# A change to a kernel

A Trainium2 kernel in Tile for eight cores. Each change is traced through the code before it is run; then its result is given, and at the end why.

## The reference

~~~python
import numpy as np
import jax
import jax.numpy as jnp
def _softmax(x, axis=-1):
    return jax.nn.softmax(x, axis=axis)
def _gelu(x):
    return jax.nn.gelu(x, approximate=True)
def _silu(x):
    return jax.nn.silu(x)
def _sigmoid(x):
    return jax.nn.sigmoid(x)
def _layernorm(x, axis=-1, eps=1e-05):
    m = jnp.mean(x, axis=axis, keepdims=True)
    v = jnp.var(x, axis=axis, keepdims=True)
    return (x - m) / jnp.sqrt(v + eps)
def _scatter_add(tgt, idx, src, axis=0):
    return tgt.at[idx].add(src)
def _segment_sum(src, seg, n):
    return jax.ops.segment_sum(src, seg, n)
kernel_name = 'mk_flamingo_gated_d1_seqx_r4_c4e83a'
def setup_float32(seed: int=0):
    np.random.seed(seed)
    _w = jnp.asarray
    def _rec_inputs():
        import jax
        import jax.numpy as jnp
        _rk = jax.random.key(0)
        x = 7.22e-05 + 1 * jax.random.normal(jax.random.fold_in(_rk, 1), (8, 512, 256), jnp.float32)
        _lenS = 512 - jax.random.randint(jax.random.fold_in(_rk, 7), (8,), 0, max(1, 512 // 4) + 1, jnp.int32)
        _lenS2 = 512 - jax.random.randint(jax.random.fold_in(_rk, 8), (8,), 0, max(1, 512 // 4) + 1, jnp.int32)
        _ctx_1024P = jax.random.normal(jax.random.fold_in(_rk, 11), (8, 16, 256), jnp.float32)
        _ctx_1024c = jax.random.dirichlet(jax.random.fold_in(_rk, 511), 0.3 * jnp.ones((16,), jnp.float32), (8, 512))
        _ctx_1024t = jnp.einsum('bsk,bkd->bsd', _ctx_1024c, _ctx_1024P)
        _ctx_1024t = _ctx_1024t * jax.lax.rsqrt(jnp.mean(jnp.square(_ctx_1024t)) + 1e-12) * 0.953939
        ctx_1024 = 4.13588e-05 + 0.999923 * (_ctx_1024t + 0.3 * jax.random.normal(jax.random.fold_in(_rk, 611), (8, 512, 256), jnp.float32))
        _g = jax.random.normal(jax.random.fold_in(_rk, 9001), (2, 1), jnp.float32)
        _g = jnp.sign(_g) * jnp.maximum(jnp.abs(_g), 1.0) + (_g == 0) * 1.0
        g_xattn = _g[0]
        g_ffn = _g[1]
        return (x, ctx_1024, g_xattn, g_ffn)
    x, ctx_1024, g_xattn, g_ffn = _rec_inputs()
    def _L0_xattn_setup():
        import jax, jax.numpy as jnp
        import numpy as np
        D_EMB = 256
        N_HEADS = 16
        D_K = D_EMB // N_HEADS
        B, L = (4, 512)
        key = jax.random.key(0)
        kx, kc, kq, kk, kv, ko = jax.random.split(key, 6)
        bound = float(np.sqrt(3.0 / D_EMB))
        uni = lambda k: jax.random.uniform(k, (D_EMB, D_EMB), jnp.float32, -bound, bound)
        return {'x': jax.random.normal(kx, (B, L, D_EMB), jnp.float32), 'context': jax.random.normal(kc, (B, L, D_EMB), jnp.float32), 'Wq': uni(kq), 'Wk': uni(kk), 'Wv': uni(kv), 'Wo': uni(ko)}
    _L0_xattn_all = _L0_xattn_setup()
    _L0_xattn_in = {k: v for k, v in _L0_xattn_all.items() if k in ('Wq', 'Wk', 'Wv', 'Wo')}
    del _L0_xattn_all
    def _L0_ffn_setup():
        import jax, jax.numpy as jnp
        import numpy as np
        H = 256
        I = 256
        E = 8
        key = jax.random.key(0)
        ks = jax.random.split(key, 8)
        s = 0.02
        x = jax.random.normal(ks[0], (4, 512, H), dtype=jnp.float32)
        Wg = jax.random.normal(ks[1], (H, E), dtype=jnp.float32) * s
        bg = jnp.zeros((E,), dtype=jnp.float32)
        W1 = jax.random.normal(ks[2], (E, H, I), dtype=jnp.float32) * s
        b1 = jnp.zeros((E, I), dtype=jnp.float32)
        W2 = jax.random.normal(ks[3], (E, I, H), dtype=jnp.float32) * s
        b2 = jnp.zeros((E, H), dtype=jnp.float32)
        return {'x': x, 'Wg': Wg, 'bg': bg, 'W1': W1, 'b1': b1, 'W2': W2, 'b2': b2}
    _L0_ffn_all = _L0_ffn_setup()
    _L0_ffn_in = {k: v for k, v in _L0_ffn_all.items() if k in ('Wg', 'bg', 'W1', 'b1', 'W2', 'b2')}
    del _L0_ffn_all
    return {'x': x, 'ctx_1024': ctx_1024, 'g_xattn': g_xattn, 'g_ffn': g_ffn, 'L0_xattn_Wq': _L0_xattn_in['Wq'], 'L0_xattn_Wk': _L0_xattn_in['Wk'], 'L0_xattn_Wv': _L0_xattn_in['Wv'], 'L0_xattn_Wo': _L0_xattn_in['Wo'], 'L0_ffn_Wg': _L0_ffn_in['Wg'], 'L0_ffn_bg': _L0_ffn_in['bg'], 'L0_ffn_W1': _L0_ffn_in['W1'], 'L0_ffn_b1': _L0_ffn_in['b1'], 'L0_ffn_W2': _L0_ffn_in['W2'], 'L0_ffn_b2': _L0_ffn_in['b2']}
def reference_float32(x, ctx_1024, g_xattn, g_ffn, L0_xattn_Wq, L0_xattn_Wk, L0_xattn_Wv, L0_xattn_Wo, L0_ffn_Wg, L0_ffn_bg, L0_ffn_W1, L0_ffn_b1, L0_ffn_W2, L0_ffn_b2):
    import jax
    import jax.numpy as jnp
    def _L0_xattn_ref(x, context, Wq, Wk, Wv, Wo):
        import jax, jax.numpy as jnp
        import numpy as np
        D_EMB = 256
        N_HEADS = 16
        D_K = D_EMB // N_HEADS
        B, L = (4, 512)
        b, length, d = x.shape
        Q = (x @ Wq.T).reshape(b, length, N_HEADS, D_K).swapaxes(-2, -1)
        K = (context @ Wk.T).reshape(b, length, N_HEADS, D_K).swapaxes(-2, -1)
        V = (context @ Wv.T).reshape(b, length, N_HEADS, D_K).swapaxes(-2, -1)
        qk = jnp.einsum('blih,bljh->blij', Q, K) / jnp.sqrt(jnp.asarray(D_K, x.dtype))
        attn = jax.nn.softmax(qk, axis=-1)
        valued = jnp.einsum('blij,bljh->blih', attn, V)
        concat = valued.swapaxes(-2, -1).reshape(b, length, d)
        return concat @ Wo.T
    def _L0_ffn_ref(x, Wg, bg, W1, b1, W2, b2):
        import jax, jax.numpy as jnp
        import numpy as np
        H = 256
        I = 256
        E = 8
        B, S, Hd = x.shape
        xf = x.reshape(-1, Hd)
        logits = xf @ Wg + bg
        gates = jax.nn.softmax(logits, axis=-1)
        idx = jnp.argmax(gates, axis=-1)
        h = jax.nn.gelu(jnp.einsum('th,ehi->tei', xf, W1) + b1, approximate=False)
        y = jnp.einsum('tei,eih->teh', h, W2) + b2
        out = jnp.take_along_axis(y, idx[:, None, None], axis=1)[:, 0, :]
        return out.reshape(B, S, Hd)
    x = x + jnp.tanh(g_xattn[0]) * _L0_xattn_ref(_layernorm(x, axis=-1), ctx_1024, L0_xattn_Wq, L0_xattn_Wk, L0_xattn_Wv, L0_xattn_Wo)
    x = x + jnp.tanh(g_ffn[0]) * _L0_ffn_ref(_layernorm(x, axis=-1), L0_ffn_Wg, L0_ffn_bg, L0_ffn_W1, L0_ffn_b1, L0_ffn_W2, L0_ffn_b2)
    return x
_drawn_inputs = setup_float32
def setup_float32(seed=0):
    import zlib
    import numpy as np
    out = dict(_drawn_inputs(seed))
    spreads = {'L0_ffn_bg': (0.0, 0.1), 'L0_ffn_b1': (0.0, 0.493), 'L0_ffn_b2': (0.0, 0.1)}
    factors = {}
    for name, (base, spread) in spreads.items():
        noise = np.random.default_rng([zlib.crc32(name.encode()), seed]).standard_normal(out[name].shape)
        drawn = base * np.exp(spread * noise) if base else spread * noise
        out[name] = jnp.asarray(drawn.astype(out[name].dtype))
    for name, factor in factors.items():
        out[name] = (out[name] * factor).astype(out[name].dtype)
    return out
def setup_inputs():
    return {k: jnp.asarray(v).astype(jnp.bfloat16) for k, v in setup_float32(0).items()}
def reference(**inputs):
    out = reference_float32(**{k: v.astype(jnp.float32) for k, v in inputs.items()})
    return jax.tree.map(lambda v: v.astype(jnp.bfloat16), out)
~~~

## The kernel

This version passes the check below. Lines that stand in the diff are not repeated here, as marked.

~~~python
from concourse import bass, mybir
from concourse.masks import make_identity
BF = mybir.dt.bfloat16
F32 = mybir.dt.float32
U32 = mybir.dt.uint32
# ... lines 6 to 226 stand in the diff
~~~

## The check

Each version is built for the chip and then run in the instruction-level simulator with its race detector on. The run must end, and the outputs must be finite and agree with the reference within bounds. A version can fail by a data race, a semaphore race, a deadlock, NaN or inf, wrong values, a read of memory that it has not written, or a refusal by the build. The simulator fills memory that was never written with NaN and refuses most reads of bytes that still belong to an earlier tile. Tile gives a tile its slot at its first write; tiles of one tag take their slots in the order in which the code first writes them, while other ready work may be reordered; a deadlock over slots is found when the kernel is built.

## Change 1, to the kernel above

~~~diff
--- before.py
+++ after.py
@@ -6,221 +6,408 @@
 ACT = mybir.ActivationFunctionType
 ALU = mybir.AluOpType
 AX = mybir.AxisListType
+ET = mybir.EngineType
 NT = 4
 G8 = [list(range(8))]
+PSUM_BUFS = {"tr": 1, "mm": 3, "z": 2, "x1": 2}
+LAG = 200
+TILE_PRIO = 4000
 def input_shard_spec():
     b = ("core_a", "core_b", "hbm")
     return {"x": (b, None, None), "ctx_1024": (b, None, None)}
+class Plan:
+    def __init__(self):
+        self.ops = {}
+    def add(self, name, eng, dur, deps, emit, alloc=None, free=(), tile=0, tab=None, after=0.0, bonus=0):
+        self.ops[name] = dict(
+            name=name, eng=eng, dur=dur, deps=list(deps), emit=emit, alloc=alloc, free=list(free),
+            tile=tile, tab=tab, after=after, bonus=bonus)
+    def schedule(self):
+        ops = self.ops
+        users = {n: [] for n in ops}
+        for o in ops.values():
+            for d in o["deps"]:
+                users[d].append(o["name"])
+        cp = {}
+        def path(n):
+            if n not in cp:
+                cp[n] = ops[n]["dur"] + max((path(u) + LAG for u in users[n]), default=0)
+            return cp[n]
+        for n in ops:
+            path(n)
+        prio = {n: cp[n] + (NT - o["tile"]) * TILE_PRIO + o["bonus"] for n, o in ops.items()}
+        end, start = {}, {}
+        free_at = {}
+        slots = {t: [0.0] * b for t, b in PSUM_BUFS.items()}
+        held = {}
+        table = None
+        todo = set(ops)
+        while todo:
+            best = None
+            for n in todo:
+                o = ops[n]
+                if any(d not in end for d in o["deps"]):
+                    continue
+                if o["alloc"] and not slots[o["alloc"][0]]:
+                    continue
+                t = max(free_at.get(o["eng"], 0.0), o["after"])
+                for d in o["deps"]:
+                    t = max(t, end[d] + (60 if ops[d]["eng"] == o["eng"] else LAG))
+                if o["alloc"]:
+                    t = max(t, min(slots[o["alloc"][0]]) + LAG)
+                key = (t - min(prio[n], 1e9) * 0.0, -prio[n])
+                if best is None or (t < best[0] - 1e-9) or (abs(t - best[0]) < 1e-9 and prio[n] > best[2]):
+                    best = (t, n, prio[n])
+            assert best, sorted(todo)
+            t, n, _ = best
+            o = ops[n]
+            for m in todo:
+                q = ops[m]
+                if q["eng"] != o["eng"] or prio[m] <= prio[n] or any(d not in end for d in q["deps"]):
+                    continue
+                if q["alloc"] and not slots[q["alloc"][0]]:
+                    continue
+                tm = max(free_at.get(q["eng"], 0.0), q["after"])
+                for d in q["deps"]:
+                    tm = max(tm, end[d] + (60 if ops[d]["eng"] == q["eng"] else LAG))
+                if q["alloc"]:
+                    tm = max(tm, min(slots[q["alloc"][0]]) + LAG)
+                if tm < t + min(o["dur"], 300) and prio[m] > prio[n]:
+                    if tm <= t + 150:
+                        n, t = m, tm
+                        o = ops[n]
+            dur = o["dur"]
+            if o["tab"] and o["tab"] != table:
+                dur += 1283
+                table = o["tab"]
+            if o["alloc"]:
+                tag, key = o["alloc"]
+                s = slots[tag]
+                s.remove(min(s))
+                held[key] = tag
+            start[n], end[n] = t, t + dur
+            free_at[o["eng"]] = t + dur
+            for key in o["free"]:
+                slots[held.pop(key)].append(end[n])
+            todo.remove(n)
+        self.start, self.end = start, end
+        return sorted(ops, key=lambda n: (start[n], end[n]))
+    def emit(self):
+        for n in self.schedule():
+            self.ops[n]["emit"]()
 def kernel(tc, ins, outs):
     nc = tc.nc
-    out = outs[0]
     with (
         tc.tile_pool(name="const", bufs=1) as cp,
-        tc.tile_pool(name="work", bufs=2) as wp,
-        tc.tile_pool(name="big", bufs=2) as bp,
-        tc.tile_pool(name="tr", bufs=2, space=bass.MemoryType.PSUM) as ptr,
-        tc.tile_pool(name="mm", bufs=4, space=bass.MemoryType.PSUM) as pmm,
-        tc.tile_pool(name="acc", bufs=2, space=bass.MemoryType.PSUM) as pacc,
+        tc.tile_pool(name="tr", bufs=PSUM_BUFS["tr"], space=bass.MemoryType.PSUM) as ptr,
+        tc.tile_pool(name="mm", bufs=PSUM_BUFS["mm"], space=bass.MemoryType.PSUM) as pmm,
+        tc.tile_pool(name="z", bufs=PSUM_BUFS["z"], space=bass.MemoryType.PSUM) as pz,
+        tc.tile_pool(name="x1", bufs=PSUM_BUFS["x1"], space=bass.MemoryType.PSUM) as px,
     ):
         every = [cp.tile([128, 8, 256], BF, name=f"every{t}") for t in range(NT)]
         with tc.collective(replica_groups=G8, shared_outs=[e[:] for e in every], sems=NT) as cc:
-            body(tc, nc, ins, out, cp, wp, bp, ptr, pmm, pacc, every, cc)
-def body(tc, nc, ins, out, cp, wp, bp, ptr, pmm, pacc, every, cc):
-    x_sb = cp.tile([128, NT, 256], BF, name="x_sb")
-    c_sb = cp.tile([128, NT, 256], BF, name="c_sb")
-    wn = {}
-    nc.sync.dma_start(out=x_sb[:], in_=ins["x"][0].rearrange("(p t) d -> p t d", t=NT))
-    nc.scalar.dma_start(out=c_sb[:], in_=ins["ctx_1024"][0].rearrange("(p t) d -> p t d", t=NT))
-    for i, w in enumerate(("Wq", "Wk", "Wv", "Wo")):
-        wn[w] = cp.tile([128, 2, 256], BF, name=f"n{w}")
-        eng = nc.sync if i % 2 == 0 else nc.scalar
-        eng.dma_start(out=wn[w][:], in_=ins["L0_xattn_" + w].rearrange("(c p) d -> p c d", p=128))
-    gx = cp.tile([128, 1], BF, name="gx")
-    gf = cp.tile([128, 1], BF, name="gf")
-    nc.gpsimd.dma_start(out=gx[:], in_=ins["g_xattn"][:].partition_broadcast(128))
-    nc.gpsimd.dma_start(out=gf[:], in_=ins["g_ffn"][:].partition_broadcast(128))
-    wg = cp.tile([128, 2, 8], BF, name="wg")
-    nc.sync.dma_start(out=wg[:], in_=ins["L0_ffn_Wg"].rearrange("(k p) e -> p k e", p=128))
-    bg = cp.tile([1, 8], BF, name="bg")
-    nc.scalar.dma_start(out=bg[:], in_=ins["L0_ffn_bg"][:].unsqueeze(0))
-    b1 = cp.tile([8, 256], BF, name="b1")
-    nc.sync.dma_start(out=b1[:], in_=ins["L0_ffn_b1"][:, :])
-    b2 = cp.tile([8, 256], BF, name="b2")
-    nc.scalar.dma_start(out=b2[:], in_=ins["L0_ffn_b2"][:, :])
-    w1 = cp.tile([128, 16, 256], BF, name="w1")
-    w2 = cp.tile([128, 16, 256], BF, name="w2")
-    nc.sync.dma_start(out=w1[:], in_=ins["L0_ffn_W1"].rearrange("e (k p) i -> p (e k) i", p=128))
-    nc.scalar.dma_start(out=w2[:], in_=ins["L0_ffn_W2"].rearrange("e (k p) i -> p (e k) i", p=128))
-    ident = cp.tile([128, 128], BF, name="ident")
-    make_identity(nc, ident[:])
-    ones = cp.tile([1, 128], BF, name="ones")
-    nc.gpsimd.memset(ones[:], 1.0)
-    iota8 = cp.tile([128, 8], F32, name="iota8")
-    nc.gpsimd.iota(iota8[:], [[1, 8]], base=0, channel_multiplier=0, allow_small_or_imprecise_dtypes=True)
-    tgx = cp.tile([128, 1], F32, name="tgx")
-    tgf = cp.tile([128, 1], F32, name="tgf")
-    nc.scalar.activation(tgx[:], gx[:], ACT.Tanh)
-    nc.scalar.activation(tgf[:], gf[:], ACT.Tanh)
-    mhalf = cp.tile([128, 1], F32, name="mhalf")
-    nc.gpsimd.memset(mhalf[:], -0.5)
-    wqkT = cp.tile([128, 2, 512], BF, name="wqkT")
-    wvT = cp.tile([128, 2, 256], BF, name="wvT")
-    woT = cp.tile([128, 2, 256], BF, name="woT")
+            with tc.manual_schedule(engines={ET.PE, ET.Activation, ET.DVE, ET.Pool, ET.SP}):
+                body(tc, nc, ins, outs[0], cp, dict(tr=ptr, mm=pmm, z=pz, x1=px), every, cc)
+def body(tc, nc, ins, out, cp, psum, every, cc):
+    P = Plan()
+    S = {}
+    def sb(name, shape, dt=BF):
+        S[name] = cp.tile(shape, dt, name=name)
+        return S[name]
+    def ps(tag, key, shape, dt=F32):
+        S[key] = psum[tag].tile(shape, dt, tag=tag, name=key)
+        return S[key]
+    V, A, PE, G = nc.vector, nc.scalar, nc.tensor, nc.gpsimd
+    x_sb = sb("x_sb", [128, NT, 256])
+    c_sb = sb("c_sb", [128, NT, 256])
+    xs = ins["x"][0].rearrange("(p t) d -> p t d", t=NT)
+    cs = ins["ctx_1024"][0].rearrange("(p t) d -> p t d", t=NT)
+    wn = {w: sb("n" + w, [128, 2, 256]) for w in ("Wq", "Wk", "Wv", "Wo")}
+    gx, gf = sb("gx", [128, 1]), sb("gf", [128, 1])
+    wg = sb("wg", [128, 2, 8])
+    bg = sb("bg", [1, 8])
+    b1 = sb("b1", [4, 4, 128])
+    b2 = sb("b2", [8, 256])
+    w1 = sb("w1", [128, 16, 256])
+    w2 = sb("w2", [128, 16, 256])
+    ident = sb("ident", [128, 128])
+    ones = sb("ones", [1, 128])
+    delta = sb("delta", [4, 4, 128])
+    iota8 = sb("iota8", [128, 8], F32)
+    mhalf = sb("mhalf", [128, 1], F32)
+    warm = sb("warm", [128, 512])
+    wqkT = sb("wqkT", [128, 2, 512])
+    wvT = sb("wvT", [128, 2, 256])
+    woT = sb("woT", [128, 2, 256])
+    tgx, tgf = sb("tgx", [128, 1], F32), sb("tgf", [128, 1], F32)
+    b2s = sb("b2s", [8, 256])
+    def wnat(w):
+        return ins["L0_xattn_" + w].rearrange("(c p) d -> p c d", p=128)
+    def dma(name, eng, dst, src, at):
+        e = {"sp": nc.sync, "act": nc.scalar, "pool": nc.gpsimd}[eng]
+        P.add(name, "dma_" + eng, 50, [], lambda: e.dma_start(out=dst, in_=src), bonus=1e6 - at)
+        P.add(name + ".in", "virt_" + name, 0, [name], lambda: None, after=at)
+    dma("d.x0", "sp", x_sb[:, 0, :], xs[:, 0, :], 2600)
+    dma("d.wq", "act", wn["Wq"][:], wnat("Wq"), 3000)
+    dma("d.c0", "sp", c_sb[:, 0, :], cs[:, 0, :], 3200)
+    dma("d.wk", "act", wn["Wk"][:], wnat("Wk"), 3600)
+    dma("d.wv", "sp", wn["Wv"][:], wnat("Wv"), 4000)
+    dma("d.x", "act", x_sb[:, 1:NT, :], xs[:, 1:NT, :], 4600)
+    dma("d.c", "sp", c_sb[:, 1:NT, :], cs[:, 1:NT, :], 5200)
+    dma("d.gx", "act", gx[:], ins["g_xattn"][:].partition_broadcast(128), 5250)
+    dma("d.wo", "sp", wn["Wo"][:], wnat("Wo"), 5600)
+    dma("d.gf", "act", gf[:], ins["g_ffn"][:].partition_broadcast(128), 5700)
+    dma("d.wg", "sp", wg[:], ins["L0_ffn_Wg"].rearrange("(k p) e -> p k e", p=128), 5900)
+    dma("d.bg", "act", bg[:], ins["L0_ffn_bg"][:].unsqueeze(0), 6000)
+    dma("d.b1", "sp", b1[:], ins["L0_ffn_b1"].rearrange("(b e) (c i) -> (e c) b i", b=4, c=2), 6100)
+    dma("d.b2", "sp", b2[:], ins["L0_ffn_b2"][:, :], 6200)
+    dma("d.w1", "sp", w1[:], ins["L0_ffn_W1"].rearrange("e (k p) i -> p (e k) i", p=128), 9500)
+    dma("d.w2", "sp", w2[:], ins["L0_ffn_W2"].rearrange("e (k p) i -> p (e k) i", p=128), 12700)
+    P.add("c.warm", "dve", 150, [], lambda: V.memset(warm[:], 0.0), bonus=1e6)
+    P.add("c.ident", "pool", 600, [], lambda: make_identity(nc, ident[:]), bonus=1e6)
+    def c_delta():
+        G.memset(delta[:], 1.0)
+        G.affine_select(out=delta[:], in_=delta[:], pattern=[[-1, 4], [0, 128]], compare_op=ALU.is_equal,
+                        fill=0.0, base=0, channel_multiplier=1)
+    P.add("c.delta", "pool", 700, ["c.ident"], c_delta)
+    P.add("c.misc", "pool", 200, ["c.ident"], lambda: (
+        G.memset(mhalf[:], -0.5), G.memset(ones[:], 1.0),
+        G.iota(iota8[:], [[1, 8]], base=0, channel_multiplier=0, allow_small_or_imprecise_dtypes=True)), bonus=1e5)
+    def warmup():
+        wps = ps("z", "warm_ps", [128, 512])
+        for _ in range(6):
+            PE.matmul(wps[:], lhsT=warm[:, 0:128], rhs=warm[:], start=True, stop=True)
+    P.add("c.warmup", "pe", 2400, ["c.warm"], warmup, alloc=("z", "warm_ps"), free=["warm_ps"], bonus=1e6)
+    P.add("c.tgx", "act", 100, ["d.gx.in"], lambda: A.activation(tgx[:], gx[:], ACT.Tanh), tab="exp")
+    P.add("c.tgf", "act", 100, ["d.gf.in"], lambda: A.activation(tgf[:], gf[:], ACT.Tanh), tab="exp")
+    P.add("c.b2s", "dve", 200, ["d.b2.in", "c.tgf"],
+          lambda: V.tensor_scalar(b2s[:], b2[:], tgf[0:8, :], None, op0=ALU.mult))
     for w in ("Wq", "Wk", "Wv", "Wo"):
-        for k in range(2):
-            pt = ptr.tile([128, 2, 128], BF, tag="tr")
-            for c in range(2):
-                nc.tensor.transpose(pt[:, c, :], wn[w][:, c, k * 128:(k + 1) * 128], ident[:])
+        key = "wt" + w
+        def tr(w=w, key=key):
+            pt = ps("tr", key, [128, 2, 256], BF)
+            for k in range(2):
+                for c in range(2):
+                    PE.transpose(pt[:, k, c * 128:(c + 1) * 128], wn[w][:, c, k * 128:(k + 1) * 128], ident[:])
+        P.add(key, "pe", 300, [f"d.{w.lower()}.in", "c.ident"], tr, alloc=("tr", key))
+        def ev(w=w, key=key):
+            pt = S[key]
             if w in ("Wq", "Wk"):
                 off = 0 if w == "Wq" else 256
-                dst = wqkT[:, k, off:off + 256].rearrange("p (i h) -> p h i", h=16)
-                src = pt[:].rearrange("p c (h i) -> p (c h) i", i=16)
+                dst = wqkT[:, :, off:off + 256].rearrange("p k (i h) -> p k h i", h=16)
+                src = pt[:].rearrange("p k (h i) -> p k h i", i=16)
                 if w == "Wq":
-                    nc.scalar.activation(dst, src, ACT.Copy, scale=0.25)
+                    A.activation(dst, src, ACT.Copy, scale=0.25)
                 else:
-                    nc.vector.tensor_copy(dst, src)
+                    V.tensor_copy(dst, src)
             elif w == "Wv":
-                nc.scalar.copy(wvT[:, k, :], pt[:].rearrange("p c o -> p (c o)"))
+                A.copy(wvT[:], pt[:])
             else:
-                nc.scalar.activation(woT[:, k, :], pt[:].rearrange("p c o -> p (c o)"), ACT.Copy, scale=tgx[:])
-    b2s = cp.tile([8, 256], BF, name="b2s")
-    nc.gpsimd.tensor_scalar(b2s[:], b2[:], tgf[0:8, :], None, op0=ALU.mult)
-    def rstd_of(mv):
-        r = wp.tile([128, 1], F32, tag="rstd", bufs=4)
-        ve = wp.tile([128, 1], F32, tag="ve", bufs=4)
-        nc.gpsimd.tensor_scalar(ve[:], mv[:, 1:2], 1e-5, None, op0=ALU.add)
-        nc.gpsimd.tensor_tensor(r[:], ve[:], mhalf[:], op=ALU.pow)
+                A.activation(woT[:], pt[:], ACT.Copy, scale=tgx[:])
+        P.add(key + ".e", "dve" if w == "Wk" else "act", 600 if w in ("Wk", "Wo") else 478,
+              [key] + (["c.tgx"] if w == "Wo" else []), ev, free=[key])
+    def rstd(t, tag, deps, bonus=0):
+        ve, r, mv = sb(f"ve{tag}{t}", [128, 1], F32), sb(f"r{tag}{t}", [128, 1], F32), S[f"mv{tag}{t}"]
+        P.add(f"{tag}ve{t}", "dve", 70, deps,
+              lambda: V.tensor_scalar(ve[:], mv[:, 1:2], 1e-5, None, op0=ALU.add), tile=t)
+        P.add(f"{tag}r{t}", "pool", 505, [f"{tag}ve{t}", "c.misc"],
+              lambda: G.tensor_tensor(r[:], ve[:], mhalf[:], op=ALU.pow), tile=t)
         return r
     for t in range(NT):
+        add = lambda name, eng, dur, deps, emit, t=t, **kw: P.add(f"{name}{t}", eng, dur, deps, emit, tile=t, **kw)
+        n = lambda *names, t=t: [f"{m}{t}" for m in names]
+        xd = ["d.x0.in"] if t == 0 else ["d.x.in"]
+        cd = ["d.c0.in"] if t == 0 else ["d.c.in"]
         xt = x_sb[:, t, :]
-        st = wp.tile([128, 6], F32, tag="st")
-        mv = wp.tile([128, 2], F32, tag="mv")
-        nc.vector.bn_stats(st[:], xt)
-        nc.vector.bn_aggr(mv[:], st[:])
-        r = rstd_of(mv)
-        xn = wp.tile([128, 256], BF, tag="xn")
-        nc.vector.tensor_scalar(xn[:], xt, mv[:, 0:1], r[:], op0=ALU.subtract, op1=ALU.mult)
-        pt = ptr.tile([128, 4, 128], BF, tag="tr")
-        for k in range(2):
-            nc.tensor.transpose(pt[:, k, :], xn[:, k * 128:(k + 1) * 128], ident[:])
-            nc.tensor.transpose(pt[:, 2 + k, :], c_sb[:, t, k * 128:(k + 1) * 128], ident[:])
-        xcT = wp.tile([128, 4, 128], BF, tag="xcT")
-        nc.scalar.copy(xcT[:], pt[:])
-        qk_ps = pmm.tile([128, 512], F32, tag="mm")
-        for k in range(2):
-            nc.tensor.matmul(qk_ps[:, 0:256], lhsT=xcT[:, k, :], rhs=wqkT[:, k, 0:256], start=k == 0, stop=k == 1)
-        for k in range(2):
-            nc.tensor.matmul(qk_ps[:, 256:512], lhsT=xcT[:, 2 + k, :], rhs=wqkT[:, k, 256:512], start=k == 0, stop=k == 1)
-        v_ps = pmm.tile([128, 256], F32, tag="mm")
-        for k in range(2):
-            nc.tensor.matmul(v_ps[:], lhsT=xcT[:, 2 + k, :], rhs=wvT[:, k, :], start=k == 0, stop=k == 1)
-        qk = wp.tile([128, 512], BF, tag="qk")
-        nc.scalar.copy(qk[:], qk_ps[:])
-        v = wp.tile([128, 256], BF, tag="v")
-        nc.scalar.copy(v[:], v_ps[:])
-        p1 = bp.tile([128, 16, 16, 16], BF, tag="prod")
-        q3 = qk[:, 0:256].rearrange("p (i h) -> p i h", h=16)
-        k3 = qk[:, 256:512].rearrange("p (j h) -> p j h", h=16)
-        sh = [128, 16, 16, 16]
-        nc.vector.tensor_tensor(
-            p1[:], q3.unsqueeze(2).to_broadcast(sh), k3.unsqueeze(1).to_broadcast(sh), op=ALU.mult)
-        s_ps = pmm.tile([128, 16, 16], F32, tag="mm")
-        for h in range(16):
-            nc.tensor.matmul(s_ps[:], lhsT=ident[:], rhs=p1[:, :, :, h], start=h == 0, stop=h == 15)
-        nmx = wp.tile([128, 16], BF, tag="nmx")
-        nc.vector.tensor_reduce(nmx[:], s_ps[:], axis=AX.X, op=ALU.max, negate=True)
-        nc.tensor.matmul(s_ps[:], lhsT=ident[:], rhs=nmx[:].unsqueeze(2).to_broadcast([128, 16, 16]),
-                         start=False, stop=True, skip_group_check=True)
-        e = wp.tile([128, 16, 16], BF, tag="e")
-        nc.scalar.activation(e[:], s_ps[:], ACT.Exp)
-        p2 = bp.tile([128, 16, 16, 16], BF, tag="prod")
+        st, mv = sb(f"sta{t}", [128, 6], F32), sb(f"mva{t}", [128, 2], F32)
+        xn, xT, cT = sb(f"xn{t}", [128, 256]), sb(f"xT{t}", [128, 2, 128]), sb(f"cT{t}", [128, 2, 128])
+        q, k_, v = sb(f"q{t}", [128, 256]), sb(f"k{t}", [128, 256]), sb(f"v{t}", [128, 256])
+        add("ast", "dve", 335, xd, lambda st=st, xt=xt: V.bn_stats(st[:], xt))
+        add("amv", "dve", 75, n("ast"), lambda st=st, mv=mv: V.bn_aggr(mv[:], st[:]))
+        r = rstd(t, "a", n("amv"))
+        if t == 0:
+            add("axn", "dve", 200, n("amv"), lambda xn=xn, xt=xt, mv=mv: V.tensor_scalar(
+                xn[:], xt, mv[:, 0:1], None, op0=ALU.subtract))
+        else:
+            add("axn", "dve", 256, n("amv", "ar"), lambda xn=xn, xt=xt, mv=mv, r=r: V.tensor_scalar(
+                xn[:], xt, mv[:, 0:1], r[:], op0=ALU.subtract, op1=ALU.mult))
+        def ctr(t=t):
+            pt = ps("tr", f"ctp{t}", [128, 2, 128], BF)
+            for k in range(2):
+                PE.transpose(pt[:, k, :], c_sb[:, t, k * 128:(k + 1) * 128], ident[:])
+        add("ctr", "pe", 160, cd + ["c.ident"], ctr, alloc=("tr", f"ctp{t}"))
+        add("cte", "act", 264, n("ctr"), lambda t=t, cT=cT: A.copy(cT[:], S[f"ctp{t}"][:]), free=[f"ctp{t}"])
+        def xtr(t=t, xn=xn):
+            pt = ps("tr", f"xtp{t}", [128, 2, 128], BF)
+            for k in range(2):
+                PE.transpose(pt[:, k, :], xn[:, k * 128:(k + 1) * 128], ident[:])
+        add("xtr", "pe", 160, n("axn"), xtr, alloc=("tr", f"xtp{t}"))
+        add("xte", "act", 264, n("xtr"), lambda t=t, xT=xT: A.copy(xT[:], S[f"xtp{t}"][:]), free=[f"xtp{t}"])
+        def qkmm(t=t, xT=xT, cT=cT):
+            p = ps("mm", f"qkp{t}", [128, 512])
+            for k in range(2):
+                PE.matmul(p[:, 0:256], lhsT=xT[:, k, :], rhs=wqkT[:, k, 0:256], start=k == 0, stop=k == 1)
+            for k in range(2):
+                PE.matmul(p[:, 256:512], lhsT=cT[:, k, :], rhs=wqkT[:, k, 256:512], start=k == 0, stop=k == 1)
+        add("qk", "pe", 440, n("xte", "cte") + ["wtWq.e", "wtWk.e"], qkmm, alloc=("mm", f"qkp{t}"))
+        if t == 0:
+            add("qe", "act", 358, n("qk", "ar"), lambda t=t, q=q, r=r: A.activation(
+                q[:], S[f"qkp{t}"][:, 0:256], ACT.Copy, scale=r[:]))
+        else:
+            add("qe", "act", 264, n("qk"), lambda t=t, q=q: A.copy(q[:], S[f"qkp{t}"][:, 0:256]))
+        add("ke", "act", 264, n("qk", "qe"), lambda t=t, k_=k_: A.copy(k_[:], S[f"qkp{t}"][:, 256:512]),
+            free=[f"qkp{t}"])
+        def vmm(t=t, cT=cT):
+            p = ps("mm", f"vp{t}", [128, 256])
+            for k in range(2):
+                PE.matmul(p[:], lhsT=cT[:, k, :], rhs=wvT[:, k, :], start=k == 0, stop=k == 1)
+        add("vm", "pe", 220, n("cte") + ["wtWv.e"], vmm, alloc=("mm", f"vp{t}"))
+        add("vev", "act", 264, n("vm"), lambda t=t, v=v: A.copy(v[:], S[f"vp{t}"][:]), free=[f"vp{t}"])
+        p1 = sb(f"p1_{t}", [128, 16, 16, 16])
+        sh = [128, 8, 16, 16]
+        q3 = q[:].rearrange("p (i h) -> p i h", h=16)
+        k3 = k_[:].rearrange("p (j h) -> p j h", h=16)
         v3 = v[:].rearrange("p (h j) -> p h j", j=16)
-        nc.vector.tensor_tensor(
-            p2[:], e[:].unsqueeze(2).to_broadcast(sh), v3.unsqueeze(1).to_broadcast(sh), op=ALU.mult)
-        val_ps = pmm.tile([128, 512], F32, tag="mm")
-        for j in range(16):
-            nc.tensor.matmul(val_ps[:, 256:272], lhsT=ident[:], rhs=e[:, :, j], start=j == 0, stop=j == 15)
-        for j in range(16):
-            nc.tensor.matmul(val_ps[:, 0:256], lhsT=ident[:], rhs=p2[:, :, :, j], start=j == 0, stop=j == 15)
-        rs = wp.tile([128, 16], F32, tag="rs")
-        nc.vector.reciprocal(rs[:], val_ps[:, 256:272])
-        vn = wp.tile([128, 256], BF, tag="vn")
-        nc.vector.tensor_tensor(
+        e = sb(f"e{t}", [128, 16, 16])
+        nmx = sb(f"nmx{t}", [128, 16])
+        p2 = sb(f"p2_{t}", [128, 16, 16, 16])
+        rs = sb(f"rs{t}", [128, 16], F32)
+        vn = sb(f"vn{t}", [128, 256])
+        for f in range(2):
+            sl = slice(f * 8, f * 8 + 8)
+            add(f"P1{f}_", "dve", 1130, n("qe", "ke"), lambda p1=p1, q3=q3, k3=k3, sl=sl: V.tensor_tensor(
+                p1[:, sl], q3[:, sl].unsqueeze(2).to_broadcast(sh), k3.unsqueeze(1).to_broadcast(sh), op=ALU.mult))
+            def smm(t=t, f=f, sl=sl, p1=p1):
+                if f == 0:
+                    ps("mm", f"sp{t}", [128, 16, 16])
+                for h in range(16):
+                    PE.matmul(S[f"sp{t}"][:, sl, :], lhsT=ident[:], rhs=p1[:, sl, :, h], start=h == 0, stop=h == 15)
+            add(f"S{f}_", "pe", 900, n(f"P1{f}_") + (n("S0_") if f else []), smm,
+                alloc=("mm", f"sp{t}") if f == 0 else None)
+        add("mx", "dve", 331, n("S0_", "S1_"), lambda t=t, nmx=nmx: V.tensor_reduce(
+            nmx[:], S[f"sp{t}"][:], axis=AX.X, op=ALU.max, negate=True))
+        add("sub", "pe", 110, n("mx"), lambda t=t, nmx=nmx: PE.matmul(
+            S[f"sp{t}"][:], lhsT=ident[:], rhs=nmx[:].unsqueeze(2).to_broadcast([128, 16, 16]),
+            start=False, stop=True, skip_group_check=True))
+        add("exp", "act", 264, n("sub"), lambda t=t, e=e: A.activation(e[:], S[f"sp{t}"][:], ACT.Exp),
+            free=[f"sp{t}"], tab="exp")
+        for f in range(2):
+            sl = slice(f * 8, f * 8 + 8)
+            add(f"P2{f}_", "dve", 1130, n("exp", "vev"), lambda p2=p2, e=e, v3=v3, sl=sl: V.tensor_tensor(
+                p2[:, sl], e[:, sl].unsqueeze(2).to_broadcast(sh), v3.unsqueeze(1).to_broadcast(sh), op=ALU.mult))
+            def vlm(t=t, f=f, sl=sl, p2=p2):
+                o = S[f"vlp{t}"][:, 0:256].rearrange("p (i h) -> p i h", h=16)
+                for j in range(16):
+                    PE.matmul(o[:, sl, :], lhsT=ident[:], rhs=p2[:, sl, :, j], start=j == 0, stop=j == 15)
+            add(f"VL{f}_", "pe", 900, n(f"P2{f}_", "sum"), vlm)
+        def summ(t=t, e=e):
+            p = ps("mm", f"vlp{t}", [128, 512])
+            for j in range(16):
+                PE.matmul(p[:, 256:272], lhsT=ident[:], rhs=e[:, :, j], start=j == 0, stop=j == 15)
+        add("sum", "pe", 420, n("exp"), summ, alloc=("mm", f"vlp{t}"))
+        add("rs", "dve", 165, n("VL0_", "VL1_"), lambda t=t, rs=rs: V.reciprocal(rs[:], S[f"vlp{t}"][:, 256:272]))
+        add("vn", "dve", 335, n("rs"), lambda t=t, vn=vn, rs=rs: V.tensor_tensor(
             vn[:].rearrange("p (h i) -> p i h", i=16),
-            val_ps[:, 0:256].rearrange("p (i h) -> p i h", h=16),
-            rs[:].unsqueeze(2).to_broadcast([128, 16, 16]), op=ALU.mult)
-        pt = ptr.tile([128, 2, 128], BF, tag="tr")
-        for k in range(2):
-            nc.tensor.transpose(pt[:, k, :], vn[:, k * 128:(k + 1) * 128], ident[:])
-        vT = wp.tile([128, 2, 128], BF, tag="vT")
-        nc.scalar.copy(vT[:], pt[:])
-        x1 = pacc.tile([128, 256], F32, tag="x1")
-        nc.tensor.matmul(x1[:], lhsT=ident[:], rhs=xt, start=True, stop=False)
-        for k in range(2):
-            nc.tensor.matmul(x1[:], lhsT=vT[:, k, :], rhs=woT[:, k, :], start=False, stop=k == 1)
-        st = wp.tile([128, 6], F32, tag="st")
-        mv = wp.tile([128, 2], F32, tag="mv")
-        nc.vector.bn_stats(st[:], x1[:])
-        nc.vector.bn_aggr(mv[:], st[:])
-        r = rstd_of(mv)
-        xn = wp.tile([128, 256], BF, tag="xn")
-        nc.vector.tensor_scalar(xn[:], x1[:], mv[:, 0:1], r[:], op0=ALU.subtract, op1=ALU.mult)
-        pt = ptr.tile([128, 2, 128], BF, tag="tr")
-        for k in range(2):
-            nc.tensor.transpose(pt[:, k, :], xn[:, k * 128:(k + 1) * 128], ident[:])
-        xT = wp.tile([128, 2, 128], BF, tag="xT")
-        nc.scalar.copy(xT[:], pt[:])
-        lg = pmm.tile([128, 8], F32, tag="mm")
-        for k in range(2):
-            nc.tensor.matmul(lg[:], lhsT=xT[:, k, :], rhs=wg[:, k, :], start=k == 0, stop=False)
-        nc.tensor.matmul(lg[:], lhsT=ones[:], rhs=bg[:], start=False, stop=True)
-        m8 = wp.tile([128, 8], F32, tag="m8")
-        nc.vector.max(m8[:], lg[:])
-        i8 = wp.tile([128, 8], U32, tag="i8")
-        nc.vector.max_index(i8[:], m8[:], lg[:])
-        i8f = wp.tile([128, 1], F32, tag="i8f")
-        nc.vector.tensor_copy(i8f[:], i8[:, 0:1])
-        oh = wp.tile([128, 8], BF, tag="oh")
-        nc.vector.tensor_scalar(oh[:], iota8[:], i8f[:], None, op0=ALU.is_equal)
-        pt = ptr.tile([8, 128], BF, tag="tr")
-        nc.tensor.transpose(pt[:], oh[:], ident[:])
-        ohT = wp.tile([8, 128], BF, tag="ohT")
-        nc.scalar.copy(ohT[:], pt[:])
-        msk = wp.tile([128, 8, 128], BF, tag="msk")
-        for half in range(2):
-            mp = pmm.tile([128, 4, 128], F32, tag="mm")
-            for q in range(4):
-                ex = half * 4 + q
-                nc.tensor.matmul(mp[:, q, :], lhsT=oh[:, ex:ex + 1].to_broadcast([128, 128]), rhs=ident[:],
-                                 start=True, stop=True)
-            nc.scalar.copy(msk[:, half * 4:half * 4 + 4, :], mp[:])
-        sh4 = [128, 8, 2, 128]
-        xm = wp.tile(sh4, BF, tag="xm")
-        nc.vector.tensor_tensor(xm[:], xT[:].unsqueeze(1).to_broadcast(sh4),
-                                msk[:].unsqueeze(2).to_broadcast(sh4), op=ALU.mult)
-        z = pmm.tile([128, 256], F32, tag="mm")
-        nc.tensor.matmul(z[:], lhsT=ohT[:], rhs=b1[:], start=True, stop=False)
-        for ex in range(8):
-            for k in range(2):
-                nc.tensor.matmul(z[:], lhsT=xm[:, ex, k, :], rhs=w1[:, ex * 2 + k, :], start=False,
-                                 stop=ex == 7 and k == 1)
-        hg = wp.tile([128, 256], BF, tag="hg")
-        nc.scalar.activation(hg[:], z[:], ACT.Gelu)
-        pt = ptr.tile([128, 2, 128], BF, tag="tr")
-        for k in range(2):
-            nc.tensor.transpose(pt[:, k, :], hg[:, k * 128:(k + 1) * 128], ident[:])
-        hT = wp.tile([128, 2, 128], BF, tag="hT")
-        nc.scalar.activation(hT[:], pt[:], ACT.Copy, scale=tgf[:])
-        hm = wp.tile(sh4, BF, tag="hm")
-        nc.vector.tensor_tensor(hm[:], hT[:].unsqueeze(1).to_broadcast(sh4),
-                                msk[:].unsqueeze(2).to_broadcast(sh4), op=ALU.mult)
-        nc.tensor.matmul(x1[:], lhsT=ohT[:], rhs=b2s[:], start=False, stop=False, skip_group_check=True)
-        for ex in range(8):
-            for k in range(2):
-                nc.tensor.matmul(x1[:], lhsT=hm[:, ex, k, :], rhs=w2[:, ex * 2 + k, :], start=False,
-                                 stop=ex == 7 and k == 1, skip_group_check=True)
-        y = wp.tile([128, 256], BF, tag="y", bufs=4)
-        nc.scalar.copy(y[:], x1[:])
-        inc = cc.remote_dma_broadcast_einops(every[t][:], y[:], remote_sem=cc.sems[t], repeat="R p f -> S p R f")
-        cc.wait_inc(cc.sems[t], inc, acquire=[every[t][:]])
-        nc.sync.dma_start(out=out.rearrange("r (p t) d -> t p r d", t=NT)[t], in_=every[t][:])
+            S[f"vlp{t}"][:, 0:256].rearrange("p (i h) -> p i h", h=16),
+            rs[:].unsqueeze(2).to_broadcast([128, 16, 16]), op=ALU.mult), free=[f"vlp{t}"])
+        vT = sb(f"vT{t}", [128, 2, 128])
+        def vtr(t=t, vn=vn):
+            pt = ps("tr", f"vtp{t}", [128, 2, 128], BF)
+            for k in range(2):
+                PE.transpose(pt[:, k, :], vn[:, k * 128:(k + 1) * 128], ident[:])
+        add("vtr", "pe", 160, n("vn"), vtr, alloc=("tr", f"vtp{t}"))
+        add("vte", "act", 264, n("vtr"), lambda t=t, vT=vT: A.copy(vT[:], S[f"vtp{t}"][:]), free=[f"vtp{t}"])
+        def x1mm(t=t, xt=xt, vT=vT):
+            p = ps("x1", f"x1p{t}", [128, 512])
+            PE.matmul(p[:, 0:256], lhsT=ident[:], rhs=xt, start=True, stop=False)
+            for k in range(2):
+                PE.matmul(p[:, 0:256], lhsT=vT[:, k, :], rhs=woT[:, k, :], start=False, stop=k == 1)
+        add("x1m", "pe", 330, n("vte") + ["wtWo.e"], x1mm, alloc=("x1", f"x1p{t}"))
+        st2, mv2 = sb(f"stb{t}", [128, 6], F32), sb(f"mvb{t}", [128, 2], F32)
+        xn2, x2T = sb(f"xn2_{t}", [128, 256]), sb(f"x2T{t}", [128, 2, 128])
+        add("bst", "dve", 331, n("x1m"), lambda t=t, st2=st2: V.bn_stats(st2[:], S[f"x1p{t}"][:, 0:256]))
+        add("bmv", "dve", 75, n("bst"), lambda st2=st2, mv2=mv2: V.bn_aggr(mv2[:], st2[:]))
+        r2 = rstd(t, "b", n("bmv"))
+        add("bxn", "dve", 452, n("br"), lambda t=t, xn2=xn2, mv2=mv2, r2=r2: V.tensor_scalar(
+            xn2[:], S[f"x1p{t}"][:, 0:256], mv2[:, 0:1], r2[:], op0=ALU.subtract, op1=ALU.mult))
+        def btr(t=t, xn2=xn2):
+            pt = ps("tr", f"btp{t}", [128, 2, 128], BF)
+            for k in range(2):
+                PE.transpose(pt[:, k, :], xn2[:, k * 128:(k + 1) * 128], ident[:])
+        add("btr", "pe", 160, n("bxn"), btr, alloc=("tr", f"btp{t}"))
+        add("bte", "act", 264, n("btr"), lambda t=t, x2T=x2T: A.copy(x2T[:], S[f"btp{t}"][:]), free=[f"btp{t}"])
+        def lgm(t=t, x2T=x2T):
+            lg = S[f"x1p{t}"][:, 256:264]
+            for k in range(2):
+                PE.matmul(lg, lhsT=x2T[:, k, :], rhs=wg[:, k, :], start=k == 0, stop=False)
+            PE.matmul(lg, lhsT=ones[:], rhs=bg[:], start=False, stop=True)
+        add("lg", "pe", 100, n("bte") + ["d.wg.in", "d.bg.in", "c.misc"], lgm)
+        m8, i8, oh = sb(f"m8{t}", [128, 8], F32), sb(f"i8{t}", [128, 8], U32), sb(f"oh{t}", [128, 8])
+        i8f = sb(f"i8f{t}", [128, 1], F32)
+        ohT = sb(f"ohT{t}", [8, 128])
+        add("m8", "dve", 130, n("lg"), lambda t=t, m8=m8: V.max(m8[:], S[f"x1p{t}"][:, 256:264]))
+        add("i8", "dve", 140, n("m8"), lambda t=t, m8=m8, i8=i8: V.max_index(i8[:], m8[:], S[f"x1p{t}"][:, 256:264]))
+        add("i8f", "dve", 130, n("i8"), lambda i8=i8, i8f=i8f: V.tensor_copy(i8f[:], i8[:, 0:1]))
+        add("oh", "dve", 133, n("i8f"), lambda i8f=i8f, oh=oh: V.tensor_scalar(
+            oh[:], iota8[:], i8f[:], None, op0=ALU.is_equal))
+        def otr(t=t, oh=oh):
+            pt = ps("tr", f"otp{t}", [8, 128], BF)
+            PE.transpose(pt[:], oh[:], ident[:])
+        add("otr", "pe", 60, n("oh"), otr, alloc=("tr", f"otp{t}"))
+        add("ote", "act", 158, n("otr"), lambda t=t, ohT=ohT: A.copy(ohT[:], S[f"otp{t}"][:]), free=[f"otp{t}"])
+        msk = sb(f"msk{t}", [128, 8, 128])
+        for hf in range(2):
+            def mm(t=t, hf=hf, oh=oh):
+                p = ps("z", f"mp{t}_{hf}", [128, 4, 128])
+                for qd in range(4):
+                    PE.matmul(p[:, qd, :], lhsT=oh[:, hf * 4 + qd:hf * 4 + qd + 1].to_broadcast([128, 128]),
+                              rhs=ident[:], start=True, stop=True)
+            add(f"M{hf}_", "pe", 220, n("oh"), mm, alloc=("z", f"mp{t}_{hf}"))
+            add(f"Me{hf}_", "act", 572, n(f"M{hf}_") + ["c.tgf"], lambda t=t, hf=hf, msk=msk: A.activation(
+                msk[:, hf * 4:hf * 4 + 4, :], S[f"mp{t}_{hf}"][:], ACT.Copy, scale=tgf[:]), free=[f"mp{t}_{hf}"])
+        g = sb(f"g{t}", [128, 8, 2, 128])
+        hm = sb(f"hm{t}", [128, 8, 2, 128])
+        for b in range(4):
+            def zm(t=t, b=b, x2T=x2T):
+                p = ps("z", f"zp{t}_{b}", [128, 4, 128])
+                PE.matmul(p[:], lhsT=b1[:, b, :], rhs=delta[:], start=True, stop=False)
+                for ec in range(4):
+                    ex, c = b * 2 + ec // 2, ec % 2
+                    for k in range(2):
+                        PE.matmul(p[:, ec, :], lhsT=w1[:, ex * 2 + k, c * 128:(c + 1) * 128], rhs=x2T[:, k, :],
+                                  start=False, stop=ec == 3 and k == 1)
+            add(f"z{b}_", "pe", 660, n("bte") + ["d.w1.in", "d.b1.in", "c.delta"], zm, alloc=("z", f"zp{t}_{b}"))
+            add(f"g{b}_", "act", 478, n(f"z{b}_"), lambda t=t, b=b, g=g: A.activation(
+                g[:, 2 * b:2 * b + 2], S[f"zp{t}_{b}"][:].rearrange("p (e c) n -> p e c n", c=2), ACT.Gelu),
+                free=[f"zp{t}_{b}"], tab="gelu")
+        add("yb", "pe", 110, n("ote") + ["c.b2s"] + n("bxn"), lambda t=t, ohT=ohT: PE.matmul(
+            S[f"x1p{t}"][:, 0:256], lhsT=ohT[:], rhs=b2s[:], start=False, stop=True, skip_group_check=True))
+        for hf in range(2):
+            sh4 = [128, 4, 2, 128]
+            es = slice(hf * 4, hf * 4 + 4)
+            add(f"hm{hf}_", "dve", 600, n(f"g{2 * hf}_", f"g{2 * hf + 1}_", f"Me{hf}_"),
+                lambda hm=hm, g=g, msk=msk, es=es: V.tensor_tensor(
+                    hm[:, es], g[:, es], msk[:, es].unsqueeze(2).to_broadcast(sh4), op=ALU.mult))
+            def ym(t=t, hf=hf, hm=hm):
+                for ex in range(hf * 4, hf * 4 + 4):
+                    for c in range(2):
+                        PE.matmul(S[f"x1p{t}"][:, 0:256], lhsT=hm[:, ex, c, :], rhs=w2[:, ex * 2 + c, :], start=False,
+                                  stop=True, skip_group_check=True)
+            add(f"y{hf}_", "pe", 880, n(f"hm{hf}_", "yb") + ["d.w2.in"], ym)
+        y = sb(f"y{t}", [128, 256])
+        add("ye", "act", 264, n("y0_", "y1_"), lambda t=t, y=y: A.copy(y[:], S[f"x1p{t}"][:, 0:256]), free=[f"x1p{t}"])
+        def send(t=t, y=y):
+            inc = cc.remote_dma_broadcast_einops(every[t][:], y[:], remote_sem=cc.sems[t], repeat="R p f -> S p R f")
+            cc.wait_inc(cc.sems[t], inc, acquire=[every[t][:]])
+        add("send", "pool", 100, n("ye"), send)
+        add("store", "dma_sp", 50, n("send"), lambda t=t: nc.sync.dma_start(
+            out=out.rearrange("r (p t) d -> t p r d", t=NT)[t], in_=every[t][:]), after=0)
+    order = ["exp0", "exp1", "exp2", "g3_0", "exp3", "g0_1"]
+    for a, b in zip(order, order[1:]):
+        if b.startswith("exp"):
+            P.ops[b]["deps"].append(a)
+    P.ops["g0_0"]["deps"].append("exp2")
+    P.ops["g0_1"]["deps"].append("exp3")
+    P.emit()
+    import builtins
+    builtins._plan = P
~~~

### Trace

1. Hunks in order.
 - `PSUM_BUFS` sets tr 1, mm 3, z 2 and x1 2. Class `Plan` adds a Python list scheduler.
 - `kernel` drops the work and big pools and opens four PSUM pools inside `tc.manual_schedule`.
 - The SBUF tiles become single-slot per-tile names. `x_sb` and `c_sb` load in two pieces. `b1` becomes [4,4,128], and `delta` and `warm` are new.
 - Weight transposes fill one [128,2,256] bf16 tile per weight.
 - Tile 0 moves the layernorm scale onto `q`.
 - The score and value products are split in halves `f`.
 - The logits move from an mm tile into columns 256:264 of `x1p{t}`, now [128,512].
 - The expert FFN runs without a mask on its input. Gelu output `g` is masked by `msk`, which is scaled by `tgf`.
 - The bias enters through `delta`, and the output accumulates into `x1p`.
 - `send` and `store` are per tile, and a forced order of exp and gelu operations ends the body.

2. PSUM and SBUF space. PSUM takes 1+3+2+2 = 8 banks. The largest tiles, [128,512] F32 and [128,4,128] F32, are 2048 bytes, one bank each. In SBUF, fixed tiles come to about 50 KB per partition (`every` 16384, `w1` and `w2` 16384, `x_sb` and `c_sb` 4096, natural weights 4096, the rest about 9 KB). Each token tile adds about 33 KB (`p1`, `p2` 16384; `g`, `hm` 8192; `msk` 2048; others). Four tiles make about 134 KB. The total near 184 KB is well below 208 KB.

3. Can the plan deadlock over slots? An operation with `alloc` is chosen only when `slots[tag]` is non-empty, and its start is at least `min(slots)+LAG`. A freeing operation appends `end[n]` when it is placed. Every dependent starts at least 60 after its producer ends, so sorting by `(start, end)` keeps producers and releases ahead of their users. With tr at one slot, each `xtr`, `ctr`, `vtr`, `btr` and `otr` has an evacuation that frees it. In the forced chain, `exp3` waits for `g3_0`, which needs tile 0 only, and tile 0 does not need `exp3`. The emitted order therefore has no cycle visible in the printed code.

4. Is the `b1` view legal? The DRAM index is (2b+e)*256 + c*128 + i. The strides are e 256 and c 128 with count 2, so `(e c)` merges to stride 128, count 4. For b=1, ec=3 it gives expert 3, chunk 1. The loop's `ex, c = b * 2 + ec // 2, ec % 2` gives 3 and 1. `delta[p, ec, n]` keeps 1.0 where p - ec equals 0, so the first matmul puts b1[ec,b,i] in every column n. The mapping agrees.

5. Do the written bits serve the FFN group? `PE.matmul(p[:], lhsT=b1[:, b, :], rhs=delta[:], start=True, stop=False)` writes all 512 columns and sets their bits. The eight later matmuls use `start=False` on 128-column parts and add. No second start occurs in that bank, so `zp` is right.

6. Does tile 0's moved scale keep the value? `xn` is x minus mean, and `qe` copies with `scale=r[:]`, a per-token [128,1] operand, on partitions that are tokens. Only Q uses the normalised x, so the product is the same.

7. Score bank, `sp0`: the question is whether two halves, each with its own start, survive a later accumulation. `smm` runs `start=h == 0` on `S[f"sp{t}"][:, sl, :]`.
 - f=0: h=0 starts on columns 0..127, h=1..15 add. Those bits are set and the data are the scores for i=0..7.
 - f=1: h=0 has `start=True` on columns 128..255 of the same 2 KiB bank. The Trainium skill's PSUM page states that a first matmul clears the bits of the whole bank on the quadrants it writes, leaving the data. All 128 partitions are written, so columns 0..127 lose their bits. h=1..15 set and add only in 128..255.
 - `mx` reads data only, so `nmx` is right for both halves.
 - `sub` runs with `start=False` over all 256 columns. Columns 128..255 add -max. Columns 0..127 have clear bits, so they are overwritten with -max.
 
 For i=0..7 `exp` then yields the same value for all 16 j. After division by its row sum, attention in that half is uniform 1/16 instead of a softmax. The previous code used one group over `s_ps[:]`, so its bits were still set at the subtraction. The failure is numeric: exp(-max) is finite and the row sums are positive for ordinary scores. `skip_group_check=True` removes the group check at that line.

8. Value bank, `vlp0`: `summ` fills columns 256:272, then VL0 starts on 0:128 and VL1 on 128:256. Each start clears bits elsewhere, but no later matmul adds to an already closed region. `rs` and `vn` read data, which stay. This bank is sound.

9. Residual bank, `x1p0`: `x1mm` starts on columns 0:256 with the identity times `xt`, then adds two matmuls. The columns now hold x plus the gated attention. `bst` and `bxn` read them. Next `lgm` runs `PE.matmul(lg, ..., start=k == 0, ...)` on `S[f"x1p{t}"][:, 256:264]`. At k=0 its start clears the bits of the whole bank, columns 0:256 included.
 - Could `yb` come before `lg`? `yb` needs `ote`, which follows `otr`, `oh`, `i8f`, `i8`, `m8` and `lg`. It is always after.
 - `yb` uses `start=False, stop=True, skip_group_check=True` on 0:256. With bits clear it overwrites the residual with the gated b2 row and sets the bits. The sixteen `ym` matmuls then add.
 
 `ye` copies bias plus FFN only, without x. The same happens for t=1, 2 and 3, so every output element loses its residual, a term of about unit size.

10. Other PSUM sharing: could a read collide with PE in `x1p`? `lg` follows `bte`, hence `bxn`; `yb` follows `i8` through `oh`. Reads and writes of that bank are ordered by data chains. `Me` and `g` evacuate whole tiles after their matmuls.

11. Unwritten reads and operands: `warm` is memset before the warmup matmuls, and `warm_ps` has no reader. `delta`, `ones`, `mhalf` and `iota8` have Pool writers that the plan places before their users. `msk` halves are written by `Me0_` and `Me1_` before `hm0_` and `hm1_`. `hm` covers experts 0..3 and 4..7, and each `ym` half reads only its own. Pool operands stay in SBUF. No bytes lacking a writer were found.

12. `send` and the wait: each tile keeps its own `cc.sems[t]` and `every[t]`, with the wait directly behind its broadcast and the store after it. Sharing across tiles does not arise.

13. Weighing. Two numeric faults occur on every schedule: half the attention rows become uniform in step 7, and the residual vanishes in step 9. The second alone moves all outputs far beyond bounds. Both leave finite values, and the hardware rule raises no error. The remaining doubt is whether a check on groups objects first in the shared `x1p` or `sp` bank; the printed code shows no such refusal. The forecast is that the run ends and the comparison with the reference fails.

Verdict before the run: it gives wrong values (chance of passing: 10 in 100).

### Result

The version gave wrong values.

~~~text
AssertionError: relative error 9.917161e-01 > 2e-2
assert 0.9917160543088347 < 0.02
~~~

## Trying a fix

Steps 7 and 9 found both faults behind relative error 9.917161e-01 against 2e-2. The second start in `sp{t}` and the logits start in `x1p{t}` clear bits that `sub` and `yb` need; each bank must keep only its first start.

~~~diff
--- before.py
+++ after.py
@@ -282,5 +282,6 @@
                     ps("mm", f"sp{t}", [128, 16, 16])
                 for h in range(16):
-                    PE.matmul(S[f"sp{t}"][:, sl, :], lhsT=ident[:], rhs=p1[:, sl, :, h], start=h == 0, stop=h == 15)
+                    PE.matmul(S[f"sp{t}"][:, sl, :], lhsT=ident[:], rhs=p1[:, sl, :, h],
+                              start=f == 0 and h == 0, stop=h == 15, skip_group_check=f == 1)
             add(f"S{f}_", "pe", 900, n(f"P1{f}_") + (n("S0_") if f else []), smm,
                 alloc=("mm", f"sp{t}") if f == 0 else None)
@@ -340,6 +341,6 @@
             lg = S[f"x1p{t}"][:, 256:264]
             for k in range(2):
-                PE.matmul(lg, lhsT=x2T[:, k, :], rhs=wg[:, k, :], start=k == 0, stop=False)
-            PE.matmul(lg, lhsT=ones[:], rhs=bg[:], start=False, stop=True)
+                PE.matmul(lg, lhsT=x2T[:, k, :], rhs=wg[:, k, :], start=False, stop=False, skip_group_check=True)
+            PE.matmul(lg, lhsT=ones[:], rhs=bg[:], start=False, stop=True, skip_group_check=True)
         add("lg", "pe", 100, n("bte") + ["d.wg.in", "d.bg.in", "c.misc"], lgm)
         m8, i8, oh = sb(f"m8{t}", [128, 8], F32), sb(f"i8{t}", [128, 8], U32), sb(f"oh{t}", [128, 8])
~~~

The first start in each bank leaves the later columns' bits clear, so their first matmul overwrites and the rest add; the earlier columns keep their bits for `sub` and `yb`. `S1_` waits for `S0_`, and `lg` comes after `x1m`. Slots and schedule stay the same. The group flag only admits a group that opens without a start, as `sub` does already. A hidden numeric fault in the new expert path is the main risk. Chance of passing: 86 in 100.

The patched version passed the check.

The run confirms that the patched version meets the bound; it was not run on a chip. The patch cures both faults. It gives up none of the change: the halves `f`, the logits in `x1p{t}` and the plan's schedule stay. The two hunks ran together, so neither is proven alone, and the run does not divide the error between them. The other banks with several starts need no mend, since no later matmul adds to their earlier columns.

## Why change 1 failed

The Trainium skill's PSUM page gives the deciding rule: a first matmul clears the written bits of the whole 2 KiB bank on the quadrants it touches, and a later matmul without it overwrites where the bit is clear and adds where it is set. Before the change, `lg` had its own mm tile and the scores were one group over `s_ps[:]`, so no second start stood before the later additions. A chip would also give wrong numbers without an error, by the same page (not run).

The trace in hindsight. The forecast before the first run was right. Step 9 decided it by placing `lg` between `x1m` and `yb`; step 7 found the same rule in the score bank. One phrase in step 1 is false: the four PSUM pools are opened outside `tc.manual_schedule`, which is entered after them and encloses only the call of `body`. Step 13's doubt whether a check on groups objects first is settled: the run reached the comparison.

To carry over. When a change places a second accumulation group in a PSUM bank, check whether its start clears the written bits of columns to which a later matmul without start must still add.
